# A change to a kernel

A Trainium2 kernel in raw Bass. Each change is traced through the code before it is run; then its result is given, and at the end why.

## The inputs

The reference program's inputs, by name, type and shape:

~~~text
x: float32 [16, 512, 128]
adj: int32 [16, 512, 512]
L0_gnn_Wqkv: float32 [384, 128]
L0_gnn_bqkv: float32 [384]
L0_gnn_Wo: float32 [128, 128]
L0_gnn_bo: float32 [128]
L0_gnn_ln1_g: float32 [128]
L0_gnn_ln1_b: float32 [128]
L0_gnn_W1: float32 [512, 128]
L0_gnn_b1: float32 [512]
L0_gnn_W2: float32 [128, 512]
L0_gnn_b2: float32 [128]
L0_gnn_ln2_g: float32 [128]
L0_gnn_ln2_b: float32 [128]
L1_gnn_adj: float32 [1]
L1_gnn_weight: float32 [4, 128, 128]
L1_gnn_bias: float32 [128]
L2_gnn_W: float32 [128, 128]
L2_gnn_a: float32 [256, 1]
L3_gnn_W: float32 [128, 128]
L3_gnn_b: float32 [128]
L3_gnn_a: float32 [4, 64]
~~~

## The kernel

This version passes the check below. Parts that the changes do not touch are left out, as marked.

~~~python
import numpy as np
import concourse.bass as bass
from concourse import mybir
from contextlib import ExitStack
B, N, D = 16, 512, 128
P = 128
C = N // P
H0, DH = 8, 16
G0 = 2
DFF = 512
F = DFF // P
R = 4
H3, DC = 4, 32
EPS = 1e-5
ALPHA = 0.2
NEG_INF = -9000000000000000.0
NEG_L0 = -1.0e30
BIG = 3.0e38
START = 1
SCALE = float(DH) ** -0.5
WORK = (["q", "k", "v", "ctx0", "ctx1", "ctxT", "wo", "x1T"] + [f"up{f}" for f in range(F)]
        + ["down", "y0T"] + [f"yw{c}" for c in range(C)] + ["rel", "relT", "y1T", "wh", "s2", "pv2", "y2T", "h3",
                                                           "s3", "pv3"])
TILES0 = [(0, h, c) for h in range(H0) for c in range(C)]
TILES2 = [(2, 0, c) for c in range(C)]
TILES3 = [(3, h, c) for h in range(H3) for c in range(C)]
TILES = TILES0 + TILES2 + TILES3
SCORES = TILES0 + [(2, 0)] + [(3, h) for h in range(H3)]
LN = 6
def build(nc, x, xT, adj, adjT, wqT, wkT, wvT, bq, bk, bv, woT, bo, w1T, b1, w2T, b2, ln1g, ln1b, ln2g, ln2b,
          rel_w, rel_b, w2g, w2gT, a2g, w3T, w3, b3c, b3r, a3, out):
    f32, bf16, i32 = mybir.dt.float32, mybir.dt.bfloat16, mybir.dt.int32
    ALU, ACT = mybir.AluOpType, mybir.ActivationFunctionType
    with ExitStack() as ctx:
        def sb(name, shape, dt=f32):
            return ctx.enter_context(nc.sbuf_tensor(name, shape, dt))
        def sem(name):
            return ctx.enter_context(nc.semaphore(name))
        def bank(name, shape=(P, 512)):
            return ctx.enter_context(nc.psum_tensor(name, list(shape), f32))
        wq_s, wk_s = sb("wq_s", [P, P]), sb("wk_s", [P, P])
        bq_s, bk_s = sb("bq_s", [P, 1]), sb("bk_s", [P, 1])
        wv_s, bv_s = sb("wv_s", [P, P]), sb("bv_s", [P, P])
# ... lines 44 to 52 left out
        LOADS = [(wq_s, wqT), (wk_s, wkT), (bq_s, bq), (bk_s, bk), (wv_s, wvT), (bv_s, bv), (wo_s, woT), (bo_s, bo),
                 (w1_s, w1T), (b1_s, b1), (w2_s, w2T), (b2_s, b2), (ln1g_s, ln1g), (ln1b_s, ln1b), (ln2g_s, ln2g),
                 (ln2b_s, ln2b), (relw_s, rel_w), (relb_s, rel_b), (w2g_s, w2g), (w2gT_s, w2gT), (a2_s, a2g),
                 (w3T_s, w3T), (w3_s, w3), (b3c_s, b3c), (b3r_s, b3r), (a3_s, a3)]
        ident = sb("ident", [P, P])
        offdiag = sb("offdiag", [P, C, 512], bf16)
        half_neg = sb("half_neg", [P, C])
        b3w = sb("b3w", [P, P])
        wa_s = sb("wa_s", [P, 2 + 2 * H3])
        wd_s = sb("wd_s", [P, 1 + H3, P])
        c3 = sb("c3", [P, 2 * H3])
        c3s = sb("c3s", [P, H3])
        xT_s, x_s = sb("xT_s", [P, 512]), sb("x_s", [P, C, P])
        adj_s, adjT_s = sb("adj_s", [P, C, 512], i32), sb("adjT_s", [P, C, 512], i32)
        bias0, bias2, bias3 = (sb(f"bias{k}", [P, C, 512], bf16) for k in (0, 2, 3))
        relT = sb("relT", [P, R, C, 512], bf16)
        qT, kT = sb("qT", [P, 512]), sb("kT", [P, 512])
        bqs = sb("bqs", [P, 1])
        head_rows = sb("head_rows", [P, H0])
        V = sb("V", [P, C * H0, 32])
        masked = sb("masked", [P, 2, 512])
        probs = sb("probs", [P, 2, 512])
        probsT_flat = sb("probsT", [P, 2 * 4 * C * 512])
        probsT = probsT_flat.rearrange("p (u h c i) -> p u h c i", u=2, h=4, c=C)
        leaky = sb("leaky", [P, 2, 512])
        aux = sb("aux", [P, 4, 512])
        targets_line = sb("targets_line", [P, 2, 512])
        qh = aux
        targets, line = aux[:, 0:2, :], aux[:, 2:4, :]
        negmax, den, rden = (sb(n, [P, len(TILES)]) for n in ("negmax", "den", "rden"))
        ctx_s = sb("ctx_s", [P, G0, 512])
        rden0 = sb("rden0", [P, G0, C, 4])
        ctxn, ctxnT = sb("ctxn", [P, C, H0, DH]), sb("ctxnT", [P, 512])
        waited = sb("waited", [P, 8])
        t_s, u_s = sb("t_s", [P, C, P]), sb("u_s", [P, C, P])
        stats, mv = sb("stats", [P, C, 6]), sb("mv", [P, C, 2])
        vare, rstd = sb("vare", [P, C]), sb("rstd", [P, C])
        x1, x1T, hT = sb("x1", [P, C, P]), sb("x1T", [P, 512]), sb("hT", [P, F, 512])
        y0T = y1T = y2T = x1T
        x2 = sb("x2", [P, C, P])
        y0 = sb("y0", [P, C, P])
        yrest = leaky
        ysplit = probsT_flat[:, C * 512:C * 512 + C * 3 * R * P // 2].bitcast(bf16)\
            .rearrange("p (c s n) -> p c s n", c=C, s=3)
        adjmax = ysplit[:, :, 0, :]
        relo = pv3_s = ctxnT
        y1 = sb("y1", [P, C, P])
        wh = sb("wh", [P, C, P])
        s_c = sb("s_c", [P, C, 1 + H3])
        y2 = sb("y2", [P, C, P])
        h3 = wh
        y3 = sb("y3", [P, C, P])
        scores = [bank(f"scores_ps{k}") for k in range(2)]
        tr = [bank(f"tr_ps{k}") for k in range(2)]
        acc = bank("acc_ps")
        work = [bank(f"work_ps{k}") for k in range(3)]
        weights_loaded = sem("weights_loaded")
        pool_const, dve_const, prep_ps, prep_sb = (sem(n) for n in ("pool_const", "dve_const", "prep_ps", "prep_sb"))
        xT_loaded, x_loaded, adj_loaded = sem("xT_loaded"), sem("x_loaded"), sem("adj_loaded")
        masks_ready, x_used = sem("masks_ready"), sem("x_used")
        qh_ready = sem("qh_ready")
        work_done = sem("work_done")
        work_out = [sem(f"work_out{k}") for k in range(3)]
        scores_done = sem("scores_done")
        d_copied = sem("d_copied")
        line_done = sem("line_done")
        masked_done = sem("masked_done")
# ... lines 120 to 128 left out
        STARTED = [masks_ready, x_used, *work_out, masked_done, exp_done, turned, probsT_act, probsT_dve, acc_out,
                   ylo, d_copied, y3_free]
        NT, NW = len(TILES), len(WORK)
        def uses(b, name):
            n = WORK.index(name)
            return work_out[n % 3], START + b * len(range(n % 3, NW, 3)) + n // 3
        def out_of(b, name):
            s, n = uses(b, name)
            return s, n + 1
        def before(b, total, n, slots=2):
            return START + b * total + max(n - slots + 1, 0)
        block = ctx.enter_context(nc.Block())
        def flat(t):
            return t.rearrange("p c d -> p (c d)")
        def chunks(t):
            return t.rearrange("p (c d) -> p c d", c=C)
        def each_chunk(row):
            return row[:].unsqueeze(1).broadcast_to([P, C, P])
        @block.sync
        def _(sp):
            for dst, src in LOADS:
                sp.dma_start(dst[:], src).then_inc(weights_loaded, 16)
            with sp.Fori(0, B) as b:
                sp.wait_ge(masks_ready, START + b)
                sp.dma_start(adj_s[:], adj[b].rearrange("(c p) j -> p c j", p=P)).then_inc(adj_loaded, 16)
                sp.dma_start(adjT_s[:], adjT[b].rearrange("(c p) j -> p c j", p=P)).then_inc(adj_loaded, 16)
                sp.wait_ge(x_used, START + b)
                sp.dma_start(xT_s[:], xT[b]).then_inc(xT_loaded, 16)
                sp.dma_start(x_s[:], x[b].rearrange("(c p) d -> p c d", p=P)).then_inc(x_loaded, 16)
            sp.wait_ge(masks_ready, START + B)
            sp.dma_start(adj_s[:], adj[0].rearrange("(c p) j -> p c j", p=P)).then_inc(adj_loaded, 16)
            sp.dma_start(adjT_s[:], adjT[0].rearrange("(c p) j -> p c j", p=P)).then_inc(adj_loaded, 16)
            sp.wait_ge(stored, B * 16)
        @block.gpsimd
        def _(pool):
            for s in STARTED:
                nc.gpsimd.sem_inc(s, START)
            nc.gpsimd.memset(ident[:], 0.0).then_inc(pool_const, 1)
            nc.gpsimd.memset(offdiag[:], NEG_L0).then_inc(pool_const, 1)
            nc.gpsimd.memset(half_neg[:], -0.5).then_inc(pool_const, 1)
            pool.wait_ge(pool_const, 3)
            nc.gpsimd.affine_select(out=ident[:], in_=ident[:], compare_op=ALU.not_equal, fill=1.0, base=0,
                                    pattern=[[-1, P]], channel_multiplier=1).then_inc(pool_const, 1)
            nc.gpsimd.affine_select(out=offdiag[:], in_=offdiag[:], compare_op=ALU.not_equal, fill=0.0, base=0,
                                    pattern=[[P, C], [-1, 512]], channel_multiplier=1).then_inc(pool_const, 1)
            nc.gpsimd.memset(head_rows[:], 1.0).then_inc(pool_const, 1)
            pool.wait_ge(pool_const, 6)
            nc.gpsimd.affine_select(out=head_rows[:], in_=head_rows[:], compare_op=ALU.is_ge, fill=0.0, base=0,
                                    pattern=[[-DH, H0]], channel_multiplier=1).then_inc(pool_const, 1)
            pool.wait_ge(pool_const, 7)
            nc.gpsimd.affine_select(out=head_rows[:], in_=head_rows[:], compare_op=ALU.is_ge, fill=0.0, base=DH - 1,
                                    pattern=[[DH, H0]], channel_multiplier=-1).then_inc(pool_const, 1)
            pool.wait_ge(pool_const, 8)
            def heads(b):
                pool.wait_ge(*out_of(b, "q"))
                for h in range(H0):
                    if h >= 4:
                        pool.wait_ge(scores_done, b * len(SCORES) + C * (h - 3))
                    nc.gpsimd.tensor_tensor(qh[:, h % 4, :], qT[:], head_rows[:, h:h + 1].broadcast_to([P, 512]),
                                            ALU.mult).then_inc(qh_ready, 1)
            def power(b, n):
                pool.wait_ge(ln_var, b * LN + n + 1)
                nc.gpsimd.tensor_tensor(rstd[:], vare[:], half_neg[:], ALU.pow).then_inc(ln_rstd, 1)
            def lines(b, tiles, first, bias):
                pool.wait_ge(masks_ready, START + b + 1)
                for t, (layer, h, c) in enumerate(tiles):
                    n = SCORES.index((layer, h)) - len(TILES0)
                    pool.wait_ge(d_copied, START + b * (1 + H3) + n + 1)
                    pool.wait_ge(masked_done, START + b * NT + first + max(t - 1, 0))
                    nc.gpsimd.tensor_tensor(line[:, t % 2, :], targets_line[:, n % 2, :], bias[:, c, :], ALU.add)\
                        .then_inc(line_done, 1)
            def layers(b):
                for n in range(4):
                    power(b, n)
                lines(b, TILES2, len(TILES0), bias2)
                power(b, 4)
                lines(b, TILES3, len(TILES0) + C, bias3)
                power(b, 5)
            def store(b):
                pool.wait_ge(ln_out, b * LN + LN)
                pool.dma_start(out[b].rearrange("(c p) d -> p c d", p=P), y3[:]).then_inc(stored, 16)
            heads(0)
            with pool.Fori(0, B - 1) as b:
                layers(b)
                store(b)
                heads(b + 1)
                pool.wait_ge(stored, b * 16 + 16)
                nc.gpsimd.sem_inc(y3_free, 1)
            layers(B - 1)
            store(B - 1)
        @block.tensor
        def _(pe):
            pe.wait_ge(weights_loaded, 16 * len(LOADS))
            pe.wait_ge(dve_const, 3)
            pe.wait_ge(pool_const, 5)
            nc.tensor.matmul(work[0][:, 0:2], w2gT_s[:], a2_s[:], start=True, stop=True)
            nc.tensor.matmul(work[0][:, 2:2 + 2 * H3], w3_s[:], a3_s[:], start=True, stop=True)
            nc.tensor.matmul(work[0][:, 16:16 + 2 * H3], b3w[:], a3_s[:], start=True, stop=True).then_inc(prep_ps, 1)
            pe.wait_ge(prep_sb, 1)
            with pe.Fori(0, B) as b:
                def begin(name):
                    pe.wait_ge(*uses(b, name))
                    return work[WORK.index(name) % 3]
                def transposes(name, src):
                    w = begin(name)
                    for c in range(C):
                        ins = nc.tensor.transpose(w[:, c * P:(c + 1) * P], src(c), ident[:])
                    ins.then_inc(work_done, 1)
                def project(name, xt, w_s):
                    w = begin(name)
                    for c in range(C):
                        ins = nc.tensor.matmul(w[:, c * P:(c + 1) * P], xt[:, c * P:(c + 1) * P], w_s,
                                               start=True, stop=True)
                    ins.then_inc(work_done, 1)
                def turn(t):
                    pe.wait_ge(exp_done, START + b * NT + t + 1)
                    pe.wait_ge((probsT_act, probsT_dve)[t % 2], START + b * (NT // 2) + t // 2)
                    for c in range(C):
                        ins = nc.tensor.transpose(tr[t % 2][:, c * P:(c + 1) * P],
                                                  probs[:, t % 2, c * P:(c + 1) * P], ident[:])
                    ins.then_inc(turned, 1)
                def probsT_full(tiles):
                    pe.wait_ge(probsT_act, START + b * (NT // 2) + tiles // 2)
                    pe.wait_ge(probsT_dve, START + b * (NT // 2) + tiles // 2)
                def pv(n, buf, tiles, value):
                    probsT_full(tiles)
                    pe.wait_ge(acc_out, START + b * 3 + n)
                    for c in range(C):
                        for h in range(4):
                            ins = nc.tensor.matmul(acc[32 * h:32 * h + 32, :], value(c, h), probsT[:, buf, h, c, :],
                                                   start=(c == 0), stop=(c == C - 1), tile_position=(0, 32 * h))
                    ins.then_inc(acc_done, 1)
                pe.wait_ge(xT_loaded, b * 16 + 16)
                for name, w_s in (("q", wq_s), ("k", wk_s)):
                    w = begin(name)
                    nc.tensor.matmul(w[:], w_s[:], xT_s[:], start=True, stop=True).then_inc(work_done, 1)
                project("v", xT_s, wv_s[:])
                for name in ("k", "v"):
                    pe.wait_ge(*out_of(b, name))
                n0 = len(TILES0)
                for t in range(n0 + 2):
                    if t < n0:
                        _l, h, c = TILES0[t]
                        if c == 0:
                            pe.wait_ge(qh_ready, b * H0 + h + 1)
                        pe.wait_ge(masked_done, before(b, NT, t))
                        nc.tensor.matmul(scores[t % 2][:], qh[:, h % 4, c * P:(c + 1) * P], kT[:],
                                         start=True, stop=True).then_inc(scores_done, 1)
                    if t >= 2:
                        turn(t - 2)
                    if t == n0 // 2 + 3:
                        pv(0, 0, n0 // 2, lambda c, h: V[:, c * H0 + h, :])
                pv(1, 1, n0, lambda c, h: V[:, c * H0 + 4 + h, :])
                for g in range(G0):
                    pe.wait_ge(acc_out, START + b * 3 + g + 1)
                    transposes(f"ctx{g}", lambda c: ctx_s[:, g, c * P:(c + 1) * P])
                pe.wait_ge(*out_of(b, "ctx0"))
                pe.wait_ge(*out_of(b, "ctx1"))
                transposes("ctxT", lambda c: ctxn[:, c, :, :].rearrange("p h d -> p (h d)"))
                pe.wait_ge(*out_of(b, "ctxT"))
                project("wo", ctxnT, wo_s[:])
                pe.wait_ge(ln_out, b * LN + 1)
                transposes("x1T", lambda c: x1[:, c, :])
                pe.wait_ge(*out_of(b, "x1T"))
                for f in range(F):
                    w = begin(f"up{f}")
                    nc.tensor.matmul(w[:], w1_s[:, f * P:(f + 1) * P], x1T[:], start=True, stop=True)\
                        .then_inc(work_done, 1)
                for f in range(F):
                    pe.wait_ge(*out_of(b, f"up{f}"))
                w = begin("down")
                for c in range(C):
                    for f in range(F):
                        ins = nc.tensor.matmul(w[:, c * P:(c + 1) * P], hT[:, f, c * P:(c + 1) * P], w2_s[:, f, :],
                                               start=(f == 0), stop=(f == F - 1))
                ins.then_inc(work_done, 1)
                pe.wait_ge(ln_out, b * LN + 3)
                transposes("y0T", lambda c: y0[:, c, :])
# ... lines 307 to 328 left out
                def attend(first, tiles, xt, s_name, wh_name, w_s, s_cols):
                    project(wh_name, xt, w_s)
                    w = begin(s_name)
                    k = s_cols.stop - s_cols.start
                    for c in range(C):
                        ins = nc.tensor.matmul(w[:, c * k:c * k + k], xt[:, c * P:(c + 1) * P], wa_s[:, s_cols],
                                               start=True, stop=True)
                    ins.then_inc(work_done, 1)
                    def targets_of(head):
                        n = SCORES.index(tiles[C * head][:2])
                        pe.wait_ge(masked_done, START + b * NT + n0)
                        pe.wait_ge(d_copied, START + b * (1 + H3) + max(n - n0 - 1, 0))
                        nc.tensor.matmul(scores[n % 2][:], wd_s[:, n - n0, :], xt[:], start=True,
                                         stop=True).then_inc(scores_done, 1)
                    targets_of(0)
                    for t in range(len(tiles) + 1):
                        if t % C == 0 and t + C < len(tiles):
                            targets_of(t // C + 1)
                        if t >= 1:
                            turn(first + t - 1)
# ... lines 349 to 355 left out
                for c in range(C):
                    for cj in range(C):
                        ins = nc.tensor.matmul(w[:, c * P:(c + 1) * P], probsT[:, 0, 0, cj, c * P:(c + 1) * P],
                                               wh[:, cj, :], start=(cj == 0), stop=(cj == C - 1))
                ins.then_inc(work_done, 1)
                pe.wait_ge(ln_out, b * LN + 5)
                transposes("y2T", lambda c: y2[:, c, :])
                pe.wait_ge(*out_of(b, "y2T"))
                attend(n0 + C, TILES3, y2T, "s3", "h3", w3T_s[:], slice(2, 2 + H3))
                pe.wait_ge(*out_of(b, "h3"))
                pv(2, 1, NT, lambda c, h: h3[:, c, h * DC:(h + 1) * DC])
                pe.wait_ge(acc_out, START + b * 3 + 3)
                transposes("pv3", lambda c: pv3_s[:, c * P:(c + 1) * P])
        @block.scalar
        def _(act):
            act.wait_ge(weights_loaded, 16 * len(LOADS))
            act.wait_ge(prep_sb, 1)
            with act.Fori(0, B) as b:
                def take(name):
                    n = WORK.index(name)
                    act.wait_ge(work_done, b * NW + n + 1)
                    return work[n % 3], work_out[n % 3]
                def copy(name, dst):
                    w, read = take(name)
                    nc.scalar.activation(dst, w[:], ACT.Copy).then_inc(read, 1)
                def exps(t):
                    act.wait_ge(masked_done, START + b * NT + t + 1)
                    act.wait_ge(turned, before(b, NT, t))
                    nc.scalar.activation(probs[:, t % 2, :], masked[:, t % 2, :], ACT.Exp, bias=negmax[:, t:t + 1],
                                         scale=-1.0, accum_out=den[:, t:t + 1]).then_inc(exp_done, 1)
                def evacuate(t, buf):
                    act.wait_ge(turned, START + b * NT + t + 1)
                    _l, h, c = TILES[t]
                    nc.scalar.activation(probsT[:, buf, h % 4, :, c * P:(c + 1) * P],
                                         tr[t % 2].rearrange("p (c i) -> p c i", c=C), ACT.Copy)\
                        .then_inc(probsT_act, 1)
                def sums(n, dst):
                    act.wait_ge(acc_done, b * 3 + n + 1)
                    nc.scalar.activation(dst, acc[:], ACT.Copy).then_inc(acc_out, 1)
                w, read = take("q")
                nc.scalar.activation(qT[:], w[:], ACT.Identity, bias=bqs[:], scale=SCALE).then_inc(read, 1)
                w, read = take("k")
                nc.scalar.activation(kT[:], w[:], ACT.Identity, bias=bk_s[:]).then_inc(read, 1)
                n0 = len(TILES0)
                for t in range(n0 + 2):
                    if t < n0:
                        exps(t)
                    if t >= 2 and t % 2 == 0:
                        evacuate(t - 2, (t - 2) // 16)
                    if t == n0 // 2 + 5:
                        sums(0, ctx_s[:, 0, :])
                sums(1, ctx_s[:, 1, :])
                copy("ctxT", ctxnT[:])
                copy("x1T", x1T[:])
                for f in range(F):
                    w, read = take(f"up{f}")
                    nc.scalar.activation(hT[:, f, :], w[:], ACT.Relu, bias=b1_s[:, f:f + 1]).then_inc(read, 1)
                copy("y0T", y0T[:])
                for c in range(C + 1):
                    if c < C:
                        act.wait_ge(work_done, b * NW + WORK.index(f"yw{c}") + 1)
                        nc.scalar.activation(ysplit[:, c, 0, :], work[WORK.index(f"yw{c}") % 3][:], ACT.Copy)\
                            .then_inc(yhi, 1)
                    if c >= 1:
                        act.wait_ge(*out_of(b, f"yw{c - 1}"))
                        nc.scalar.activation(ysplit[:, c - 1, 1, :], yrest[:, (c - 1) % 2, :], ACT.Copy)\
                            .then_inc(ymid, 1)
                w, read = take("rel")
                nc.scalar.activation(relo[:], w[:], ACT.Identity, bias=relb_s[:]).then_inc(read, 1)
                def attend(first, tiles, k0, buf):
                    def copy_targets(head):
                        n = SCORES.index(tiles[C * head][:2]) - n0
                        act.wait_ge(scores_done, b * len(SCORES) + n0 + n + 1)
                        act.wait_ge(masked_done, START + b * NT + n0 + C * max(n - 1, 0))
                        nc.scalar.activation(targets[:, n % 2, :], scores[n % 2][:], ACT.Copy)
                        nc.scalar.activation(targets_line[:, n % 2, :], scores[n % 2][:], ACT.Copy,
                                             scale=ALPHA / (1 - ALPHA))\
                            .then_inc(d_copied, 1)
                    copy_targets(0)
                    for t in range(len(tiles) + 1):
                        if t % C == 1 and t + C - 1 < len(tiles):
                            copy_targets(t // C + 1)
                        if t < len(tiles):
                            exps(first + t)
                        if t >= 1 and (t - 1) % 2 == 0:
                            evacuate(first + t - 1, buf)
                copy("y1T", y1T[:])
                copy("wh", wh[:])
                attend(n0, TILES2, 0, 0)
                copy("y2T", y2T[:])
                attend(n0 + C, TILES3, 1, 1)
                sums(2, pv3_s[:])
        @block.vector
        def _(dve):
            nc.vector.memset(V[:], 1.0).then_inc(dve_const, 1)
            dve.wait_ge(weights_loaded, 16 * len(LOADS))
            nc.vector.tensor_scalar(bqs[:], bq_s[:], SCALE, None, ALU.mult).then_inc(dve_const, 1)
            nc.vector.tensor_copy(b3w[:], b3c_s[:].broadcast_to([P, P])).then_inc(dve_const, 1)
            dve.wait_ge(prep_ps, 1)
            nc.vector.tensor_copy(wa_s[:], work[0][:, 0:2 + 2 * H3]).then_inc(dve_const, 1)
            nc.vector.tensor_copy(c3[:], work[0][:, 16:16 + 2 * H3]).then_inc(dve_const, 1)
            dve.wait_ge(dve_const, 5)
            nc.vector.tensor_copy(wd_s[:, 0, :], wa_s[:, 1:2].broadcast_to([P, P])).then_inc(dve_const, 1)
            for h in range(H3):
                k = 2 + H3 + h
                nc.vector.tensor_copy(wd_s[:, 1 + h, :], wa_s[:, k:k + 1].broadcast_to([P, P])).then_inc(dve_const, 1)
            nc.vector.tensor_tensor(c3s[:], c3[:, 0:H3], c3[:, H3:2 * H3], ALU.add).then_inc(prep_sb, 1)
            dve.wait_ge(prep_sb, 1)
            dve.wait_ge(pool_const, 5)
            dve.wait_ge(adj_loaded, 32)
            nc.vector.tensor_tensor(adjmax, adj_s[:], adjT_s[:], ALU.max).then_inc(dve_chain, 1)
            dve.wait_ge(dve_chain, 1)
            nc.vector.scalar_tensor_tensor(bias0[:], adjmax, 0.0, offdiag[:], ALU.is_le, ALU.mult)\
                .then_inc(dve_chain, 1)
            dve.wait_ge(dve_chain, 2)
            with dve.Fori(0, B) as b:
                nc.vector.sem_clear(dve_chain)
                chain = [0]
                def link(ins):
                    chain[0] += 1
                    ins.then_inc(dve_chain, 1)
                def linked():
                    dve.wait_ge(dve_chain, chain[0])
                def take(name):
                    n = WORK.index(name)
                    dve.wait_ge(work_done, b * NW + n + 1)
                    return work[n % 3], work_out[n % 3]
                def layernorm(n, src, dst, gain=None, shift=None):
                    linked()
                    for c in range(C):
                        link(nc.vector.bn_stats(stats[:, c, :], src[:, c, :]))
                    linked()
                    for c in range(C):
                        link(nc.vector.bn_aggr(mv[:, c, :], stats[:, c, :]))
                    linked()
                    nc.vector.tensor_scalar(vare[:], mv[:, :, 1], EPS, None, ALU.add).then_inc(ln_var, 1)
                    dve.wait_ge(ln_rstd, b * LN + n + 1)
                    if gain is None:
                        for c in range(C):
                            ins = nc.vector.tensor_scalar(dst[:, c, :], src[:, c, :], mv[:, c, 0:1], rstd[:, c:c + 1],
                                                          ALU.subtract, ALU.mult)
                            if c < C - 1:
                                link(ins)
                        ins.then_inc(ln_out, 1)
                    else:
                        for c in range(C):
                            link(nc.vector.tensor_scalar(dst[:, c, :], src[:, c, :], mv[:, c, 0:1], rstd[:, c:c + 1],
                                                         ALU.subtract, ALU.mult))
                        linked()
                        link(nc.vector.tensor_tensor(dst[:], dst[:], each_chunk(gain), ALU.mult))
                        linked()
                        nc.vector.tensor_tensor(dst[:], dst[:], each_chunk(shift), ALU.add).then_inc(ln_out, 1)
                w, read = take("v")
                nc.vector.tensor_tensor(V.rearrange("p (c h) k -> p c h k", c=C)[:, :, :, 0:DH],
                                        w.rearrange("p (c h d) -> p c h d", c=C, h=H0),
                                        bv_s.rearrange("p (h d) -> p h d", h=H0).unsqueeze(1)
                                        .broadcast_to([P, C, H0, DH]), ALU.add).then_inc(read, 1)
                linked()
                def mask(t, src, bias, scale=1.0):
                    nc.vector.tensor_tensor_reduce(out=masked[:, t % 2, :], in0=src, in1=bias, scale=-scale, scalar=BIG,
                                                   op0=ALU.add, op1=ALU.min, accum_out=negmax[:, t:t + 1])\
                        .then_inc(masked_done, 1)
                def evacuate(t, buf):
                    dve.wait_ge(turned, START + b * NT + t + 1)
                    _l, h, c = TILES[t]
                    nc.vector.tensor_copy(probsT[:, buf, h % 4, :, c * P:(c + 1) * P],
                                          tr[t % 2].rearrange("p (c i) -> p c i", c=C)).then_inc(probsT_dve, 1)
                def other_mask(k):
                    if k == 0:
                        link(nc.vector.tensor_scalar(bias2[:], adj_s[:], 0.0, NEG_INF, ALU.is_le, ALU.mult))
                    elif k == 1:
                        link(nc.vector.tensor_scalar(bias3[:], adj_s[:], 1.0, NEG_INF, ALU.not_equal, ALU.mult))
                    else:
                        ins = nc.vector.tensor_scalar(relT[:, k - 2, :, :], adjT_s[:], float(k - 1), None,
                                                      ALU.is_equal)
                        if k < 1 + R:
                            link(ins)
                        else:
                            ins.then_inc(masks_ready, 1)
# ... lines 535 to 556 left out
                w, read = take("wo")
                nc.vector.tensor_tensor(flat(u_s), w[:], flat(t_s), ALU.add).then_inc(read, 1)
                dve.wait_ge(*out_of(b, "wo"))
                layernorm(0, u_s, x1, ln1g_s, ln1b_s)
                dve.wait_ge(ln_out, b * LN + 1)
                link(nc.vector.tensor_tensor(t_s[:], x1[:], each_chunk(b2_s), ALU.add))
                linked()
                w, read = take("down")
                nc.vector.tensor_tensor(flat(u_s), w[:], flat(t_s), ALU.add).then_inc(read, 1)
                dve.wait_ge(*out_of(b, "down"))
                layernorm(1, u_s, x2, ln2g_s, ln2b_s)
                dve.wait_ge(ln_out, b * LN + 2)
                nc.vector.tensor_tensor(flat(t_s), flat(x_s), flat(x2), ALU.add).then_inc(x_used, 1)
                dve.wait_ge(x_used, START + b + 1)
                layernorm(2, t_s, y0)
                for c in range(C + 1):
# ... lines 573 to 588 left out
                def attend(first, tiles, k0, buf):
                    for t in range(len(tiles) + 2):
                        if t < len(tiles):
                            _l, h, c = tiles[t]
                            n = SCORES.index(tiles[t][:2]) - n0
                            dve.wait_ge(d_copied, START + b * (1 + H3) + n + 1)
                            dve.wait_ge(exp_done, START + b * NT + first + max(t - 1, 0))
                            dve.wait_ge(line_done, b * len(TILES2 + TILES3) + first - n0 + t + 1)
                            link(nc.vector.tensor_scalar(leaky[:, t % 2, :], targets[:, n % 2, :],
                                                         s_c[:, c, k0 + h:k0 + h + 1], 0.0, ALU.add, ALU.max))
                            linked()
                            mask(first + t, leaky[:, t % 2, :], line[:, t % 2, :], 1 - ALPHA)
                        if t >= 2 and (t - 2) % 2 == 1:
                            evacuate(first + t - 2, buf)
# ... lines 603 to 645 left out
def kernel(**inputs):
# ... lines 647 to 650 left out
    def rows(a):
        return np.broadcast_to(a, (P, a.size))
    a3 = v["L3_gnn_a"]
# ... lines 654 to 670 left out
    }
    nc = bacc.Bacc("TRN2", target_bir_lowering=False, num_devices=1)
    data, args = {}, []
    for name, a in arrays.items():
        data[f"{name}_in"] = np.ascontiguousarray(a)
        args.append(nc.dram_tensor(f"{name}_in", a.shape, mybir.dt.from_np(a.dtype), kind="ExternalInput").ap())
    args.append(nc.dram_tensor("out", v["x"].shape, mybir.dt.float32, kind="ExternalOutput").ap())
    build(nc, *args)
    return run_bass_kernel_spmd(nc, [data], core_ids=[0]).results[0]["out"]
~~~

## The check

Each version is built for the chip and then run in the instruction-level simulator with its race detector on. The run must end, and the outputs must be finite and agree with the reference within bounds. A version can fail by a data race, a semaphore race, a deadlock, NaN or inf, wrong values, a read of memory that it has not written, or a refusal by the build. The simulator fills memory that was never written with NaN and refuses most reads of bytes that still belong to an earlier tile.

## Change 1, to the kernel above

~~~diff
--- before.py
+++ after.py
@@ -18,7 +18,7 @@
 BIG = 3.0e38
 START = 1
 SCALE = float(DH) ** -0.5
-WORK = (["q", "k", "v", "ctx0", "ctx1", "ctxT", "wo", "x1T"] + [f"up{f}" for f in range(F)]
+WORK = (["ctx0", "ctx1", "ctxT", "wo", "q", "k", "v", "x1T"] + [f"up{f}" for f in range(F)]
         + ["down", "y0T"] + [f"yw{c}" for c in range(C)] + ["rel", "relT", "y1T", "wh", "s2", "pv2", "y2T", "h3",
                                                            "s3", "pv3"])
 TILES0 = [(0, h, c) for h in range(H0) for c in range(C)]
@@ -27,8 +27,10 @@
 TILES = TILES0 + TILES2 + TILES3
 SCORES = TILES0 + [(2, 0)] + [(3, h) for h in range(H3)]
 LN = 6
+PRODUCTS = [(0, 0), (0, 1), (1, 0), (1, 1), (0, 2), (2, 0), (1, 2), (2, 1)]
+assert len(PRODUCTS) * DH == P
 def build(nc, x, xT, adj, adjT, wqT, wkT, wvT, bq, bk, bv, woT, bo, w1T, b1, w2T, b2, ln1g, ln1b, ln2g, ln2b,
-          rel_w, rel_b, w2g, w2gT, a2g, w3T, w3, b3c, b3r, a3, out):
+          rel_w, rel_b, w2g, w2gT, a2g, w3T, w3, b3c, b3r, a3, parts_d, out):
     f32, bf16, i32 = mybir.dt.float32, mybir.dt.bfloat16, mybir.dt.int32
     ALU, ACT = mybir.AluOpType, mybir.ActivationFunctionType
     with ExitStack() as ctx:
@@ -56,7 +58,7 @@
                  (w3T_s, w3T), (w3_s, w3), (b3c_s, b3c), (b3r_s, b3r), (a3_s, a3)]
         ident = sb("ident", [P, P])
         offdiag = sb("offdiag", [P, C, 512], bf16)
-        half_neg = sb("half_neg", [P, C])
+        half_neg, one = sb("half_neg", [P, C]), sb("one", [P, 1])
         b3w = sb("b3w", [P, P])
         wa_s = sb("wa_s", [P, 2 + 2 * H3])
         wd_s = sb("wd_s", [P, 1 + H3, P])
@@ -66,9 +68,8 @@
         adj_s, adjT_s = sb("adj_s", [P, C, 512], i32), sb("adjT_s", [P, C, 512], i32)
         bias0, bias2, bias3 = (sb(f"bias{k}", [P, C, 512], bf16) for k in (0, 2, 3))
         relT = sb("relT", [P, R, C, 512], bf16)
-        qT, kT = sb("qT", [P, 512]), sb("kT", [P, 512])
+        stack = sb("stack", [P, 2, H0, 512], bf16)
         bqs = sb("bqs", [P, 1])
-        head_rows = sb("head_rows", [P, H0])
         V = sb("V", [P, C * H0, 32])
         masked = sb("masked", [P, 2, 512])
         probs = sb("probs", [P, 2, 512])
@@ -77,10 +78,12 @@
         leaky = sb("leaky", [P, 2, 512])
         aux = sb("aux", [P, 4, 512])
         targets_line = sb("targets_line", [P, 2, 512])
-        qh = aux
+        qk = targets_line
         targets, line = aux[:, 0:2, :], aux[:, 2:4, :]
+        parts = aux.rearrange("p a i -> p (a i)")[:, 0:3 * 512].bitcast(bf16).rearrange("p (s q i) -> p s q i", s=3, q=2)
+        qk_rest = leaky
         negmax, den, rden = (sb(n, [P, len(TILES)]) for n in ("negmax", "den", "rden"))
-        ctx_s = sb("ctx_s", [P, G0, 512])
+        ctx_s = leaky
         rden0 = sb("rden0", [P, G0, C, 4])
         ctxn, ctxnT = sb("ctxn", [P, C, H0, DH]), sb("ctxnT", [P, 512])
         waited = sb("waited", [P, 8])
@@ -89,17 +92,17 @@
         vare, rstd = sb("vare", [P, C]), sb("rstd", [P, C])
         x1, x1T, hT = sb("x1", [P, C, P]), sb("x1T", [P, 512]), sb("hT", [P, F, 512])
         y0T = y1T = y2T = x1T
-        x2 = sb("x2", [P, C, P])
+        x2 = u_s
         y0 = sb("y0", [P, C, P])
         yrest = leaky
         ysplit = probsT_flat[:, C * 512:C * 512 + C * 3 * R * P // 2].bitcast(bf16)\
             .rearrange("p (c s n) -> p c s n", c=C, s=3)
         adjmax = ysplit[:, :, 0, :]
         relo = pv3_s = ctxnT
-        y1 = sb("y1", [P, C, P])
+        y1 = x1
         wh = sb("wh", [P, C, P])
         s_c = sb("s_c", [P, C, 1 + H3])
-        y2 = sb("y2", [P, C, P])
+        y2 = y0
         h3 = wh
         y3 = sb("y3", [P, C, P])
         scores = [bank(f"scores_ps{k}") for k in range(2)]
@@ -110,7 +113,9 @@
         pool_const, dve_const, prep_ps, prep_sb = (sem(n) for n in ("pool_const", "dve_const", "prep_ps", "prep_sb"))
         xT_loaded, x_loaded, adj_loaded = sem("xT_loaded"), sem("x_loaded"), sem("adj_loaded")
         masks_ready, x_used = sem("masks_ready"), sem("x_used")
-        qh_ready = sem("qh_ready")
+        first_ps, first_sb = sem("first_ps"), sem("first_sb")
+        split_step = sem("split_step")
+        parts_stored, stack_loaded = sem("parts_stored"), sem("stack_loaded")
         work_done = sem("work_done")
         work_out = [sem(f"work_out{k}") for k in range(3)]
         scores_done = sem("scores_done")
@@ -148,16 +153,35 @@
         def _(sp):
             for dst, src in LOADS:
                 sp.dma_start(dst[:], src).then_inc(weights_loaded, 16)
-            with sp.Fori(0, B) as b:
-                sp.wait_ge(masks_ready, START + b)
+            def load_adj(b):
                 sp.dma_start(adj_s[:], adj[b].rearrange("(c p) j -> p c j", p=P)).then_inc(adj_loaded, 16)
                 sp.dma_start(adjT_s[:], adjT[b].rearrange("(c p) j -> p c j", p=P)).then_inc(adj_loaded, 16)
-                sp.wait_ge(x_used, START + b)
-                sp.dma_start(xT_s[:], xT[b]).then_inc(xT_loaded, 16)
+            def load_x(b):
                 sp.dma_start(x_s[:], x[b].rearrange("(c p) d -> p c d", p=P)).then_inc(x_loaded, 16)
-            sp.wait_ge(masks_ready, START + B)
-            sp.dma_start(adj_s[:], adj[0].rearrange("(c p) j -> p c j", p=P)).then_inc(adj_loaded, 16)
-            sp.dma_start(adjT_s[:], adjT[0].rearrange("(c p) j -> p c j", p=P)).then_inc(adj_loaded, 16)
+            def stack_parts(b):
+                sp.wait_ge(split_step, b * 4 + 4)
+                sp.dma_start(parts_d, parts[:]).then_inc(parts_stored, 16)
+                sp.wait_ge(parts_stored, b * 16 + 16)
+                for k, pair in enumerate(PRODUCTS):
+                    for side, part in enumerate(pair):
+                        sp.dma_start(stack[k * DH:(k + 1) * DH, side, :, :],
+                                     parts_d[:, part, side, :].rearrange("(h d) i -> d h i", d=DH))\
+                            .then_inc(stack_loaded, 16)
+            def ahead(b, following):
+                sp.wait_ge(masks_ready, START + b + 1)
+                load_adj(following)
+                sp.dma_start(xT_s[:], xT[following]).then_inc(xT_loaded, 16)
+                stack_parts(b + 1)
+            sp.dma_start(xT_s[:], xT[0]).then_inc(xT_loaded, 16)
+            load_adj(0)
+            load_x(0)
+            stack_parts(0)
+            with sp.Fori(0, B - 1) as b:
+                ahead(b, b + 1)
+                sp.wait_ge(x_used, START + b + 1)
+                load_x(b + 1)
+            ahead(B - 1, 0)
+            sp.wait_ge(stack_loaded, (B + 1) * 16 * 2 * len(PRODUCTS))
             sp.wait_ge(stored, B * 16)
         @block.gpsimd
         def _(pool):
@@ -171,21 +195,17 @@
                                     pattern=[[-1, P]], channel_multiplier=1).then_inc(pool_const, 1)
             nc.gpsimd.affine_select(out=offdiag[:], in_=offdiag[:], compare_op=ALU.not_equal, fill=0.0, base=0,
                                     pattern=[[P, C], [-1, 512]], channel_multiplier=1).then_inc(pool_const, 1)
-            nc.gpsimd.memset(head_rows[:], 1.0).then_inc(pool_const, 1)
+            nc.gpsimd.memset(one[:], 1.0).then_inc(pool_const, 1)
             pool.wait_ge(pool_const, 6)
-            nc.gpsimd.affine_select(out=head_rows[:], in_=head_rows[:], compare_op=ALU.is_ge, fill=0.0, base=0,
-                                    pattern=[[-DH, H0]], channel_multiplier=1).then_inc(pool_const, 1)
-            pool.wait_ge(pool_const, 7)
-            nc.gpsimd.affine_select(out=head_rows[:], in_=head_rows[:], compare_op=ALU.is_ge, fill=0.0, base=DH - 1,
-                                    pattern=[[DH, H0]], channel_multiplier=-1).then_inc(pool_const, 1)
-            pool.wait_ge(pool_const, 8)
-            def heads(b):
-                pool.wait_ge(*out_of(b, "q"))
-                for h in range(H0):
-                    if h >= 4:
-                        pool.wait_ge(scores_done, b * len(SCORES) + C * (h - 3))
-                    nc.gpsimd.tensor_tensor(qh[:, h % 4, :], qT[:], head_rows[:, h:h + 1].broadcast_to([P, 512]),
-                                            ALU.mult).then_inc(qh_ready, 1)
+            ones = one[:].unsqueeze(1).broadcast_to([P, 2, 512])
+            def split(b):
+                nc.gpsimd.tensor_tensor(parts[:, 0], qk[:], ones, ALU.mult).then_inc(split_step, 1)
+                pool.wait_ge(split_step, b * 4 + 1)
+                nc.gpsimd.tensor_tensor(qk_rest[:], qk[:], parts[:, 0], ALU.subtract).then_inc(split_step, 1)
+                pool.wait_ge(split_step, b * 4 + 2)
+                nc.gpsimd.tensor_tensor(parts[:, 1], qk_rest[:], ones, ALU.mult).then_inc(split_step, 1)
+                pool.wait_ge(split_step, b * 4 + 3)
+                nc.gpsimd.tensor_tensor(parts[:, 2], qk_rest[:], parts[:, 1], ALU.subtract).then_inc(split_step, 1)
             def power(b, n):
                 pool.wait_ge(ln_var, b * LN + n + 1)
                 nc.gpsimd.tensor_tensor(rstd[:], vare[:], half_neg[:], ALU.pow).then_inc(ln_rstd, 1)
@@ -198,7 +218,11 @@
                     nc.gpsimd.tensor_tensor(line[:, t % 2, :], targets_line[:, n % 2, :], bias[:, c, :], ALU.add)\
                         .then_inc(line_done, 1)
             def layers(b):
-                for n in range(4):
+                power(b, 0)
+                for name in ("q", "k"):
+                    pool.wait_ge(*out_of(b, name))
+                split(b + 1)
+                for n in range(1, 4):
                     power(b, n)
                 lines(b, TILES2, len(TILES0), bias2)
                 power(b, 4)
@@ -207,11 +231,11 @@
             def store(b):
                 pool.wait_ge(ln_out, b * LN + LN)
                 pool.dma_start(out[b].rearrange("(c p) d -> p c d", p=P), y3[:]).then_inc(stored, 16)
-            heads(0)
+            pool.wait_ge(first_sb, 3)
+            split(0)
             with pool.Fori(0, B - 1) as b:
                 layers(b)
                 store(b)
-                heads(b + 1)
                 pool.wait_ge(stored, b * 16 + 16)
                 nc.gpsimd.sem_inc(y3_free, 1)
             layers(B - 1)
@@ -225,6 +249,14 @@
             nc.tensor.matmul(work[0][:, 2:2 + 2 * H3], w3_s[:], a3_s[:], start=True, stop=True)
             nc.tensor.matmul(work[0][:, 16:16 + 2 * H3], b3w[:], a3_s[:], start=True, stop=True).then_inc(prep_ps, 1)
             pe.wait_ge(prep_sb, 1)
+            pe.wait_ge(xT_loaded, 16)
+            for w, w_s in zip(scores, (wq_s, wk_s)):
+                nc.tensor.matmul(w[:], w_s[:], xT_s[:], start=True, stop=True).then_inc(first_ps, 1)
+            for c in range(C):
+                ins = nc.tensor.matmul(tr[0][:, c * P:(c + 1) * P], xT_s[:, c * P:(c + 1) * P], wv_s[:],
+                                       start=True, stop=True)
+            ins.then_inc(first_ps, 1)
+            pe.wait_ge(first_sb, 3)
             with pe.Fori(0, B) as b:
                 def begin(name):
                     pe.wait_ge(*uses(b, name))
@@ -258,21 +290,13 @@
                             ins = nc.tensor.matmul(acc[32 * h:32 * h + 32, :], value(c, h), probsT[:, buf, h, c, :],
                                                    start=(c == 0), stop=(c == C - 1), tile_position=(0, 32 * h))
                     ins.then_inc(acc_done, 1)
-                pe.wait_ge(xT_loaded, b * 16 + 16)
-                for name, w_s in (("q", wq_s), ("k", wk_s)):
-                    w = begin(name)
-                    nc.tensor.matmul(w[:], w_s[:], xT_s[:], start=True, stop=True).then_inc(work_done, 1)
-                project("v", xT_s, wv_s[:])
-                for name in ("k", "v"):
-                    pe.wait_ge(*out_of(b, name))
+                pe.wait_ge(stack_loaded, b * 32 * len(PRODUCTS) + 32 * len(PRODUCTS))
                 n0 = len(TILES0)
                 for t in range(n0 + 2):
                     if t < n0:
                         _l, h, c = TILES0[t]
-                        if c == 0:
-                            pe.wait_ge(qh_ready, b * H0 + h + 1)
                         pe.wait_ge(masked_done, before(b, NT, t))
-                        nc.tensor.matmul(scores[t % 2][:], qh[:, h % 4, c * P:(c + 1) * P], kT[:],
+                        nc.tensor.matmul(scores[t % 2][:], stack[:, 0, h, c * P:(c + 1) * P], stack[:, 1, h, :],
                                          start=True, stop=True).then_inc(scores_done, 1)
                     if t >= 2:
                         turn(t - 2)
@@ -287,6 +311,11 @@
                 transposes("ctxT", lambda c: ctxn[:, c, :, :].rearrange("p h d -> p (h d)"))
                 pe.wait_ge(*out_of(b, "ctxT"))
                 project("wo", ctxnT, wo_s[:])
+                pe.wait_ge(xT_loaded, b * 16 + 32)
+                for name, w_s in (("q", wq_s), ("k", wk_s)):
+                    w = begin(name)
+                    nc.tensor.matmul(w[:], w_s[:], xT_s[:], start=True, stop=True).then_inc(work_done, 1)
+                project("v", xT_s, wv_s[:])
                 pe.wait_ge(ln_out, b * LN + 1)
                 transposes("x1T", lambda c: x1[:, c, :])
                 pe.wait_ge(*out_of(b, "x1T"))
@@ -370,6 +399,13 @@
         def _(act):
             act.wait_ge(weights_loaded, 16 * len(LOADS))
             act.wait_ge(prep_sb, 1)
+            def q_out(bank, read):
+                nc.scalar.activation(qk[:, 0, :], bank[:], ACT.Identity, bias=bqs[:], scale=SCALE).then_inc(read, 1)
+            def k_out(bank, read):
+                nc.scalar.activation(qk[:, 1, :], bank[:], ACT.Identity, bias=bk_s[:]).then_inc(read, 1)
+            act.wait_ge(first_ps, 2)
+            q_out(scores[0], first_sb)
+            k_out(scores[1], first_sb)
             with act.Fori(0, B) as b:
                 def take(name):
                     n = WORK.index(name)
@@ -392,10 +428,6 @@
                 def sums(n, dst):
                     act.wait_ge(acc_done, b * 3 + n + 1)
                     nc.scalar.activation(dst, acc[:], ACT.Copy).then_inc(acc_out, 1)
-                w, read = take("q")
-                nc.scalar.activation(qT[:], w[:], ACT.Identity, bias=bqs[:], scale=SCALE).then_inc(read, 1)
-                w, read = take("k")
-                nc.scalar.activation(kT[:], w[:], ACT.Identity, bias=bk_s[:]).then_inc(read, 1)
                 n0 = len(TILES0)
                 for t in range(n0 + 2):
                     if t < n0:
@@ -406,6 +438,8 @@
                         sums(0, ctx_s[:, 0, :])
                 sums(1, ctx_s[:, 1, :])
                 copy("ctxT", ctxnT[:])
+                q_out(*take("q"))
+                k_out(*take("k"))
                 copy("x1T", x1T[:])
                 for f in range(F):
                     w, read = take(f"up{f}")
@@ -441,6 +475,7 @@
                             evacuate(first + t - 1, buf)
                 copy("y1T", y1T[:])
                 copy("wh", wh[:])
+                act.wait_ge(parts_stored, b * 16 + 32)
                 attend(n0, TILES2, 0, 0)
                 copy("y2T", y2T[:])
                 attend(n0 + C, TILES3, 1, 1)
@@ -462,6 +497,13 @@
             nc.vector.tensor_tensor(c3s[:], c3[:, 0:H3], c3[:, H3:2 * H3], ALU.add).then_inc(prep_sb, 1)
             dve.wait_ge(prep_sb, 1)
             dve.wait_ge(pool_const, 5)
+            def v_out(bank, read):
+                nc.vector.tensor_tensor(V.rearrange("p (c h) k -> p c h k", c=C)[:, :, :, 0:DH],
+                                        bank.rearrange("p (c h d) -> p c h d", c=C, h=H0),
+                                        bv_s.rearrange("p (h d) -> p h d", h=H0).unsqueeze(1)
+                                        .broadcast_to([P, C, H0, DH]), ALU.add).then_inc(read, 1)
+            dve.wait_ge(first_ps, 3)
+            v_out(tr[0], first_sb)
             dve.wait_ge(adj_loaded, 32)
             nc.vector.tensor_tensor(adjmax, adj_s[:], adjT_s[:], ALU.max).then_inc(dve_chain, 1)
             dve.wait_ge(dve_chain, 1)
@@ -505,12 +547,6 @@
                         link(nc.vector.tensor_tensor(dst[:], dst[:], each_chunk(gain), ALU.mult))
                         linked()
                         nc.vector.tensor_tensor(dst[:], dst[:], each_chunk(shift), ALU.add).then_inc(ln_out, 1)
-                w, read = take("v")
-                nc.vector.tensor_tensor(V.rearrange("p (c h) k -> p c h k", c=C)[:, :, :, 0:DH],
-                                        w.rearrange("p (c h d) -> p c h d", c=C, h=H0),
-                                        bv_s.rearrange("p (h d) -> p h d", h=H0).unsqueeze(1)
-                                        .broadcast_to([P, C, H0, DH]), ALU.add).then_inc(read, 1)
-                linked()
                 def mask(t, src, bias, scale=1.0):
                     nc.vector.tensor_tensor_reduce(out=masked[:, t % 2, :], in0=src, in1=bias, scale=-scale, scalar=BIG,
                                                    op0=ALU.add, op1=ALU.min, accum_out=negmax[:, t:t + 1])\
@@ -560,6 +596,7 @@
                 layernorm(0, u_s, x1, ln1g_s, ln1b_s)
                 dve.wait_ge(ln_out, b * LN + 1)
                 link(nc.vector.tensor_tensor(t_s[:], x1[:], each_chunk(b2_s), ALU.add))
+                v_out(*take("v"))
                 linked()
                 w, read = take("down")
                 nc.vector.tensor_tensor(flat(u_s), w[:], flat(t_s), ALU.add).then_inc(read, 1)
@@ -674,6 +711,7 @@
     for name, a in arrays.items():
         data[f"{name}_in"] = np.ascontiguousarray(a)
         args.append(nc.dram_tensor(f"{name}_in", a.shape, mybir.dt.from_np(a.dtype), kind="ExternalInput").ap())
+    args.append(nc.dram_tensor("parts", (P, 3, 2, N), mybir.dt.bfloat16, kind="Internal").ap())
     args.append(nc.dram_tensor("out", v["x"].shape, mybir.dt.float32, kind="ExternalOutput").ap())
     build(nc, *args)
     return run_bass_kernel_spmd(nc, [data], core_ids=[0]).results[0]["out"]
~~~

### Trace

1. The hunks, in order.
 - `WORK` moves q, k, v behind `wo`; `PRODUCTS` and a DRAM argument `parts_d` appear.
 - SBUF: `one` and `stack` are new. `head_rows`, `qT`, `kT` go. `qk` = `targets_line`, `parts` = a bf16 view of `aux`, `qk_rest` = `ctx_s` = `leaky`, `x2` = `u_s`, `y1` = `x1`, `y2` = `y0`.
 - Semaphores: `qh_ready` goes; `first_ps`, `first_sb`, `split_step`, `parts_stored`, `stack_loaded` come.
 - SP: xT and adj load one batch ahead, then `parts` goes to DRAM and back into `stack`.
 - Pool: `split` replaces `heads`.
 - PE: first q/k/v use `scores` and `tr[0]`; later ones follow `wo`; scores read `stack`.
 - ACT: `q_out`, `k_out`, and a `parts_stored` wait. DVE: `v_out` before the loop and after layernorm 0.
 - Host: an Internal bf16 tensor (128, 3, 2, 512).

2. Do the work banks still rotate correctly? Order is ctx0 0, ctx1 1, ctxT 2, wo 3, q 4, k 5, v 6, x1T 7, so banks 0, 1, 2, 0, 1, 2, 0, 1. PE issues wo, q, k, v, x1T in that order. At b=0, `begin("v")` wants `work_out[0]` >= 1+2=3, after ctx0 and wo are read. up1 (n=9, bank 0) wants 4, the v read. NW stays 28 and the per-bank counts 10, 9, 9. DVE takes wo before v; ACT takes ctxT, q, k, x1T. The order agrees on every engine.

3. Prologue. PE puts q and k in `scores[0]`, `scores[1]` and v in `tr[0]`, raising `first_ps` to 3. ACT waits 2, DVE waits 3; PE matmuls complete in program order by the Trainium skill's tensor page, so 2 means q and k. PE and Pool wait `first_sb` 3, the sum of two ACT reads and one DVE read, so no score or turn overwrites a bank early. `bqs` is written before DVE raises `prep_sb`, for which ACT waits. The V memset precedes `v_out` with `dve.wait_ge(dve_const, 5)` between them. The prologue closes.

4. Shapes and arithmetic. `aux` is 2048 fp32 a row; 1536 become 3072 bf16 = 3·2·512. It covers both target rows and `line` row 0. `one` broadcasts to [P, 2, 512], and Pool touches SBUF only. The three bf16 parts are hi, mid, low of scaled q and k. `stack[16k+d, side, h, i]` receives feature 16h+d, since "(h d) i -> d h i" matches the head layout; 8 products of 16 rows fill K=128. Only low×low, about 2^-32 relative, is dropped. Each matmul writes 512 fp32 columns of one bank, bf16 by bf16. Every row of `stack` is filled before use: 16 DMAs cover 8 row groups by 2 sides.

5. Do the split's steps order themselves? Each of the four Pool instructions increments `split_step`, with waits for b·4+1, +2, +3 between them, and SP waits b·4+4 before reading. Batch 0 reaches 4, the call `split(1)` in loop trip 0 reaches 8, the last `split(B)` reaches 68. `one` is the sixth constant increment and Pool waits 6; PE and DVE still need only 5, `ident` and `offdiag`.

6. DMA ordering. The read of `parts_d` follows `sp.wait_ge(parts_stored, b * 16 + 16)`, full completion, as the skill's DMA page requires. Sixteen DMAs at 16 give 256 per batch; PE waits b·256+256, which needs all of them. Can `stack_parts(b+1)` overwrite `stack` or `parts_d` early? It waits for split(b+1), which waits for q of batch b, which PE issued after its scores and after `stack_loaded` for b. No. The closing wait is 17·256 = 4352, matching B+1 rounds.

7. `xT_s`. `ahead(b)` overwrites it after `masks_ready` >= START+b+1, raised by DVE in batch b, after DVE consumed v (prologue or previous batch), the last PE reader. PE's q of batch b waits `b * 16 + 32`: 32 at b=0, i.e. xT[1]. The call `ahead(B - 1, 0)` after the loop loads xT[0] again, so PE's wait of 272 is met.

8. `aux` and `targets_line` under two names. In batch b, `q_out` writes `qk`; the last reader was `lines` of b−1, whose `line_done` fed DVE's masks and then ACT's exps. Split then writes `parts`; the last users of `targets`/`line` are DVE masks of b−1, ahead of PE's q through the score chain. The next ACT write of both buffers is `copy_targets`, preceded by `act.wait_ge(parts_stored, b * 16 + 32)`: at b=0 that is the second store, so Pool's reads and the DMA read are over. Pool's `line` write waits on `d_copied` after that. This was the sharpest place and it closes.

9. `leaky` under four names. `sums` writes `ctx_s` in batch b; it waits `acc_done`, behind scores, behind `stack_loaded`, behind split(b). PE's ctx transposes precede q on its queue, so split(b+1) may write `qk_rest`. Then DVE writes `yrest` at the yw stage: could Pool still be reading? `power(b, 1)` is issued after split(b+1); each Pool core goes in order, and DVE waits `ln_rstd` for layernorm 1 first. Ordered.

10. `V`, `x2`, `y1`, `y2`. PE's pv(0) and pv(1) precede its v matmul, so `v_out` cannot overtake them; next-batch pv follows `begin("up1")`, which waits that v read. `layernorm(1, u_s, x2)` becomes in place: stats are linked before the normalisation, and each element is rewritten at its own address. `x1` was read by DVE and by x1T long before y1; y0T likewise precedes y2. Residual uses in the left-out DVE lines cannot be examined, which leaves some doubt.

11. Deadlock? Pool does power 0 before waiting for q and k, so DVE can finish layernorm 0 and then take v. SP needs `masks_ready`, then split, then `x_used` of batch b; none needs SP's later load_x(b+1). ACT's `parts_stored` wait precedes attend, while SP's store needs only Pool. No cycle is visible.

12. Space. Added 16384+4; freed 4096+32+4096+3·2048=14368: growth 2020 bytes. The printed large buffers come to 194,048 bytes (189.5 KiB), the small ones about 1.5 KiB. Weights are left out; shapes their uses imply give about 14,400. That is about 205 KiB against roughly 208, so it should fit, not provably.

13. Weighing: no certain fault emerges. The riskiest new access is ACT's target copy over `parts`, closed by the `parts_stored` wait. Remaining doubt lies in hidden residual reads and the tight SBUF total. A pass is forecast.

Verdict before the run: it passes the check (chance of passing: 81 in 100).

### Result

The version passed the check.

## Why change 1 passed

A near version failed with a semaphore race:

~~~text
SemaphoreRace: DVE (I-1916) increments semaphore 111:first_sb from 2 to 3 and is not ordered after Pool (I-204)'s wait for it >= 2, which can be met by Activation (I-1433) (incremented it to 1), Activation (I-1434) (incremented it to 2) and also by Activation (I-1433) (incremented it to 1) and this update: on hardware the wait may pass after either.
~~~

From that version to this one:

~~~diff
--- before.py
+++ after.py
@@ -59,5 +59,5 @@
         ident = sb("ident", [P, P])
         offdiag = sb("offdiag", [P, C, 512], bf16)
-        half_neg = sb("half_neg", [P, C])
+        half_neg, one = sb("half_neg", [P, C]), sb("one", [P, 1])
         b3w = sb("b3w", [P, P])
         wa_s = sb("wa_s", [P, 2 + 2 * H3])
@@ -196,11 +196,13 @@
             nc.gpsimd.affine_select(out=offdiag[:], in_=offdiag[:], compare_op=ALU.not_equal, fill=0.0, base=0,
                                     pattern=[[P, C], [-1, 512]], channel_multiplier=1).then_inc(pool_const, 1)
-            pool.wait_ge(pool_const, 5)
+            nc.gpsimd.memset(one[:], 1.0).then_inc(pool_const, 1)
+            pool.wait_ge(pool_const, 6)
+            ones = one[:].unsqueeze(1).broadcast_to([P, 2, 512])
             def split(b):
-                nc.gpsimd.tensor_copy(parts[:, 0], qk[:]).then_inc(split_step, 1)
+                nc.gpsimd.tensor_tensor(parts[:, 0], qk[:], ones, ALU.mult).then_inc(split_step, 1)
                 pool.wait_ge(split_step, b * 4 + 1)
                 nc.gpsimd.tensor_tensor(qk_rest[:], qk[:], parts[:, 0], ALU.subtract).then_inc(split_step, 1)
                 pool.wait_ge(split_step, b * 4 + 2)
-                nc.gpsimd.tensor_copy(parts[:, 1], qk_rest[:]).then_inc(split_step, 1)
+                nc.gpsimd.tensor_tensor(parts[:, 1], qk_rest[:], ones, ALU.mult).then_inc(split_step, 1)
                 pool.wait_ge(split_step, b * 4 + 3)
                 nc.gpsimd.tensor_tensor(parts[:, 2], qk_rest[:], parts[:, 1], ALU.subtract).then_inc(split_step, 1)
@@ -230,5 +232,5 @@
                 pool.wait_ge(ln_out, b * LN + LN)
                 pool.dma_start(out[b].rearrange("(c p) d -> p c d", p=P), y3[:]).then_inc(stored, 16)
-            pool.wait_ge(first_sb, 2)
+            pool.wait_ge(first_sb, 3)
             split(0)
             with pool.Fori(0, B - 1) as b:
~~~

The place that the near version broke is the prologue handoff to Pool. `first_sb` is shared: `q_out(scores[0], first_sb)` and `k_out(scores[1], first_sb)` on Activation add one each, and `v_out(tr[0], first_sb)` on DVE adds a third, with no order between the two engines. Pool's `split(0)` reads both halves of `qk`, so it needs both Activation writes. The line that keeps this right is `pool.wait_ge(first_sb, 3)`: three is the total, so every way of meeting it includes q and k. PE waits for 3 as well.

The near version had `pool.wait_ge(first_sb, 2)`. The message states the rule: Pool's (I-204) wait for 2 can be met by Activation I-1433 and I-1434, or by I-1433 plus DVE I-1916. The second set is most likely q and v, leaving `qk[:, 1, :]` possibly unwritten when `split(0)` reads it. On a chip that could split stale k bytes (not run). The blamed increments stand unchanged in the passing version; only the threshold protects them.

Inside the loop the question does not arise: Pool waits on `out_of(b, "q")` and `out_of(b, "k")`, on separate bank semaphores, and the reads of each bank are ordered by PE's `begin`, which waits for the bank's previous read before its next matmul.

The trace in hindsight. The forecast was right. Step 3 decided it: it took `first_sb` 3 as the sum of two ACT reads and one DVE read, though it did not say that 2 would be ambiguous. Step 11, "SP's store needs only Pool", is false: `ahead` first waits `masks_ready`, raised by DVE, and Pool's split waits for ACT's q and k; still no cycle shows. Step 12, "the small ones about 1.5 KiB", is false: the printed small buffers other than weights sum to 1,136 bytes; its 194,048 and 2,020 recount correctly. Steps 7 and 10 rested partly on left-out DVE lines, and step 12 on guessed weight shapes. The result settles the SBUF fit and, for the simulator, the hidden residual reads.

To carry over. When several engines increment one semaphore, check that a wait's threshold cannot be met by a subset that omits a producer the waiter reads; here only the full total of 3 guarantees both q and k.
